# A change to a kernel

A Trainium2 kernel in raw Bass for eight cores. Each change is traced through the code before it is run; then its result is given, and at the end why.

## The inputs

From the reference program:

~~~python
kernel_name = 'mk_decoder_postln_d2_seqx_r8_d0ede3'
~~~

The reference program's inputs, by name, type and shape, before any split over the cores:

~~~text
x: float32 [16, 64, 512]
ctx_4096: float32 [16, 64, 512]
L0_attn_weight_qkv: float32 [6144, 512]
L0_attn_weight_proj: float32 [512, 4096]
L0_xattn_Wq: float32 [512, 512]
L0_xattn_bq: float32 [512]
L0_xattn_Wk: float32 [512, 512]
L0_xattn_bk: float32 [512]
L0_xattn_Wv: float32 [512, 512]
L0_xattn_bv: float32 [512]
L0_xattn_interference: float32 [16, 4, 4]
L0_xattn_amp: float32 [1]
L0_xattn_Wo: float32 [512, 512]
L0_xattn_bo: float32 [512]
L0_ffn_W_base: float32 [512, 512]
L0_ffn_b_base: float32 [512]
L0_ffn_W_router: float32 [8, 512]
L0_ffn_b_router: float32 [8]
L0_ffn_lora_A: float32 [8, 512, 16]
L0_ffn_lora_B: float32 [8, 16, 512]
L1_attn_Wq: float32 [4096, 512]
L1_attn_Wk: float32 [1024, 512]
L1_attn_Wv: float32 [1024, 512]
L1_attn_Wo: float32 [512, 4096]
L1_xattn_Wq: float32 [512, 512]
L1_xattn_bq: float32 [512]
L1_xattn_Wk: float32 [512, 128]
L1_xattn_bk: float32 [128]
L1_xattn_Wv: float32 [512, 128]
L1_xattn_bv: float32 [128]
L1_xattn_Wo: float32 [512, 512]
L1_xattn_bo: float32 [512]
L1_ffn_router_w: float32 [512, 16]
L1_ffn_router_b: float32 [16]
L1_ffn_router_bias: float32 [16]
L1_ffn_ew1: float32 [16, 512, 128]
L1_ffn_eb1: float32 [16, 128]
L1_ffn_ew2: float32 [16, 512, 128]
L1_ffn_eb2: float32 [16, 128]
L1_ffn_ew3: float32 [16, 128, 512]
L1_ffn_eb3: float32 [16, 512]
L1_ffn_sw1: float32 [512, 256]
L1_ffn_sb1: float32 [256]
L1_ffn_sw2: float32 [512, 256]
L1_ffn_sb2: float32 [256]
L1_ffn_sw3: float32 [256, 512]
L1_ffn_sb3: float32 [512]
~~~

## The kernel

This version passes the check below. Parts that the changes do not touch are left out, as marked.

~~~python
from contextlib import ExitStack
import numpy as np
import concourse.bass as bass
from concourse import mybir
F32 = mybir.dt.float32
F32R = mybir.dt.float32r
ALU = mybir.AluOpType
ACT = mybir.ActivationFunctionType
AX = mybir.AxisListType
CORES = 8
P = 128
SEQ_A, SEQ_B, DM = 16, 64, 512
BATCHES = SEQ_A // CORES
KC = DM // P
GROUPS, QPG, HD = 8, 4, 128
HEADS = GROUPS * QPG
SB = SEQ_B
# ... lines 18 to 30 left out
def wait(engine, semaphore, value):
    if value > 0:
        engine.wait_ge(semaphore, value)
# ... lines 34 to 41 left out
class WeightStream:
# ... lines 43 to 72 left out
    def high(self, act, n):
# ... lines 74 to 77 left out
        self.nc.scalar.copy(self.w_hi[:, m % SPLIT_SLOTS, 0:w], self.raw[:, n % RAW_SLOTS, 0:w]).then_inc(self.hi_done, 1)
# ... lines 79 to 83 left out
    def ready(self, pe, n):
        if n in self.split_at:
            pe.wait_ge(self.lo_done, self.split_at[n] + 1)
        else:
            self.arrived(pe, n)
# ... lines 89 to 91 left out
    def columns(self, n, start, stop):
        return self.raw[:, n % RAW_SLOTS, start:stop]
class Core:
    def __init__(self, nc, ctx, d):
        self.nc, self.d = nc, d
        sb = lambda name, shape, dt=F32: ctx.enter_context(nc.sbuf_tensor(name, shape, dt))
        self.stream = WeightStream(nc, ctx, d["weights"])
        self.x = sb("x", [P, DM])
        self.xT = sb("xT", [P, KC, P])
        self.ident = sb("ident", [P, P])
        self.ctx_raw = sb("ctx_raw", [P, KC, P])
        self.bank = ctx.enter_context(nc.psum_tensor("banks", [P, 8, 512], F32))
        self.sem = lambda name: nc.alloc_semaphore(name=name)
        self.norm_semaphores = [self.sem("norm_" + name) for name in Norm.NAMES]
        self.cross_semaphores = [self.sem("cross_" + name) for name in CrossAttention.NAMES]
        self.still = sb("still", [P, P])
# ... lines 108 to 112 left out
    def project(self, pe, out, blocks, n, start=True, stop=True, source=None, chunks=range(KC)):
        x = self.xT if source is None else source
        per_block = KC // len(blocks)
        for k in chunks:
            if k % per_block == 0:
                self.stream.ready(pe, blocks[k // per_block])
            col = k % per_block * n
            mm = pe.matmul(out, x[:, k, :], self.stream.columns(blocks[k // per_block], col, col + n),
                           start=start and k == 0, stop=stop and k == KC - 1, skip_group_check=True)
        return mm
# ... lines 123 to 127 left out
class Norm:
    CHAIN = 6
    HALF = DM // 2
    NAMES = ("step", "dev_done", "normed", "turned", "x_front_done", "x_back_done")
    def __init__(self, core, ctx, name, i, out_bank, turn_banks, out_done):
        self.core, self.nc, self.i = core, core.nc, i
        sb = lambda n, shape: ctx.enter_context(core.nc.sbuf_tensor(f"{name}_{n}", shape, F32))
# ... lines 135 to 140 left out
    def rows(self, dve):
# ... lines 142 to 147 left out
        nc.vector.tensor_scalar(self.neg_half[:], self.mv[:, 1:2], -0.5, -0.5 * EPS, ALU.mult, ALU.add).then_inc(self.step, 1)
        dve.wait_ge(self.dev_done, self.i + 1)
        nc.vector.reciprocal(self.rstd[:], self.dev[:]).then_inc(self.step, 1)
# ... lines 151 to 154 left out
        nc.vector.scalar_tensor_tensor(out=self.rstd[:], in0=self.newton[:], scalar=1.5, in1=self.rstd[:],
                                       op0=ALU.add, op1=ALU.mult).then_inc(self.step, 1)
# ... lines 157 to 161 left out
    def root(self, act, after=None):
# ... lines 163 to 168 left out
    def turn(self, pe):
        for h in range(2):
            pe.wait_ge(self.normed, 2 * self.i + h + 1)
            for k in range(KC // 2):
                col = h * self.HALF + k * P
                mm = pe.transpose(self.turn_banks[h][:, k * P:(k + 1) * P], self.core.x[:, col:col + P], self.core.ident[:])
            mm.then_inc(self.turned, 1)
    def front(self, act):
        act.wait_ge(self.turned, 2 * self.i + 1)
        self.nc.scalar.copy(self.halves(self.core.xT, 0), self.turn_banks[0]).then_inc(self.x_front_done, 1)
    def back(self, dve):
        dve.wait_ge(self.turned, 2 * self.i + 2)
        self.nc.vector.tensor_copy(self.halves(self.core.xT, 1), self.turn_banks[1]).then_inc(self.x_back_done, 1)
    def ready(self, pe):
        pe.wait_ge(self.x_front_done, self.i + 1)
        pe.wait_ge(self.x_back_done, self.i + 1)
class Constants:
    def __init__(self, core, ctx, name, widths, rows={}):
        self.d = {n: core.d[f"{name}_{n}"] for n in widths}
        self.rows = rows
# ... lines 189 to 199 left out
class ColumnAttention:
    def __init__(self, core, ctx):
        self.core, self.nc = core, core.nc
        sb = lambda name, shape, dt=F32, where=ctx: where.enter_context(core.nc.sbuf_tensor(f"l0a_{name}", shape, dt))
# ... lines 204 to 207 left out
        self.top, self.total, self.inv = [sb(n, [P, QUARTERS, QUARTER_PAIRS]) for n in ("top", "total", "inv")]
# ... lines 209 to 225 left out
        self.wq, self.wk = {}, {}
# ... lines 227 to 234 left out
        self.rows = [block(BLOCK, (self.averaged[5], 2 * (i + 1))) for i in range(JS // 2)]
        self.wv, self.wo = [], {}
# ... lines 237 to 243 left out
    def sync(self, sp):
        core, d = self.core, self.core.d
        sp.dma_start(core.xT[:].rearrange("p k n -> p (k n)"), d["xqT"]).then_inc(self.xq_loaded, 16)
# ... lines 247 to 249 left out
        sp.dma_start(core.ident[:], d["ident"]).then_inc(core.ident_loaded, 16)
# ... lines 251 to 253 left out
        sp.dma_start(core.ctx_raw[:].rearrange("p k n -> p (k n)"), d["ctxT"]).then_inc(core.ctx_loaded, 16)
    def prob_bank(self, q):
        return (4, 5, 0, 1)[q]
    def tensor(self, pe):
        core, bank, stream = self.core, self.core.bank, self.core.stream
        def query(g):
            wait(pe, self.qT_lo_done, g - 1)
            per_block = KC // len(self.wq[g])
            for k in range(KC):
# ... lines 263 to 265 left out
                for h in range(QPG):
                    col = k % per_block * DM + h * HD
                    mm = pe.matmul(bank[:, g % 2, h * P:(h + 1) * P], stream.columns(n, col, col + HD), core.xT[:, k, :],
                                   start=k == 0 and h == 0, stop=k == KC - 1, skip_group_check=True)
            mm.then_inc(self.q_done, 1)
        def absorb(g):
            pe.wait_ge(self.qT_lo_done, g + 1)
            stream.ready(pe, self.wk[g // 2])
            for c in range(KC):
                wait(pe, (self.qk_even_done, self.qk_odd_done)[c % 2], 2 * (g - 1) + c // 2 + 1)
                col = g % 2 * DM + c * P
                w_hi, w_lo = stream.halves(self.wk[g // 2], col, col + P)
                three_pass(pe, bank[:, 4 + c, :], w_hi, w_lo, self.qT_hi[:, g % 2], self.qT_lo[:, g % 2], True, True).then_inc(self.absorbed, 1)
        def scores(q, j):
            wait(pe, self.masked, q - 1)
# ... lines 281 to 289 left out
        def turn_scores(q):
# ... lines 291 to 293 left out
            wait(pe, self.shifted, q - 1)
# ... lines 295 to 297 left out
        def turn_probs(q):
            pe.wait_ge(self.prob_ready, q + 1)
# ... lines 300 to 303 left out
        def average(j):
# ... lines 305 to 308 left out
            for c in (2, 3, 0, 1):
                for r in range(2):
                    b, rows = 4 + 2 * (c // 2) + r, slice(64 * r, 64 * (r + 1))
                    if c % 2 == 0:
                        wait(pe, self.u_back_done if c == 2 else self.u_front_done, 2 * (j - 1) + r + 1)
                    col = j % 2 * DM + c * P
                    mm = pe.matmul(bank[:, b, c % 2 * 2 * P:(c % 2 + 1) * 2 * P], stream.columns(self.rows[j // 2], col, col + P)[rows],
                                   self.pbd[rows, j].rearrange("p i n -> p (i n)"), start=True, stop=True,
                                   skip_group_check=True, tile_position=(64 * r, 0))
                    if c % 2 == 1:
                        mm.then_inc(self.averaged[b], 1)
        def values(g):
            wait(pe, self.o_lo_done, g - 1)
            if g % 2 == 0:
                stream.ready(pe, self.wv[g // 2])
            for n, k in enumerate((2, 3, 0, 1)):
                if g == 0 and k % 2 == 0:
                    pe.wait_ge(self.u_back_done if k == 2 else self.u_front_done, 2 * JS)
                col = g % 2 * DM + k * P
# ... lines 328 to 387 left out
    def next_outputs(self, g):
        blocks = [n for pair in self.wo.values() for n in pair]
        return blocks[2:3] if g == 0 else blocks[2 * g + 1:2 * g + 3]
    def scalar(self, act):
        nc, bank, stream = self.nc, self.core.bank, self.core.stream
        def read_absorbed(g):
            for c in (1, 3):
                act.wait_ge(self.absorbed, KC * g + c + 1)
                nc.scalar.copy(*self.absorbed_keys(g, c)).then_inc(self.qk_odd_done, 1)
        for g in range(GROUPS):
            act.wait_ge(self.q_done, g + 1)
            wait(act, self.absorbed, KC * (g - 1))
            nc.scalar.copy(self.qT_hi[:, g % 2], bank[:, g % 2, :]).then_inc(self.qT_hi_done, 1)
# ... lines 401 to 408 left out
        def read_probs(q):
            act.wait_ge(self.prob_turned, q + 1)
            nc.scalar.copy(*self.diagonal(q, 0))
            nc.scalar.copy(*self.diagonal(q, 1)).then_inc(self.pbd_front_done, 1)
        def read_averages(j):
            for r in range(2):
                act.wait_ge(self.averaged[4 + r], j + 1)
                nc.scalar.copy(*self.averages(j, 0, r)).then_inc(self.u_front_done, 1)
# ... lines 417 to 429 left out
        for g in range(GROUPS):
            act.wait_ge(self.o_done, g + 1)
            wait(act, self.out_done, 2 * (g - 1))
            nc.scalar.copy(*self.by_row(self.oT_hi, g)).then_inc(self.o_hi_done, 1)
# ... lines 434 to 436 left out
        nc, bank, stream = self.nc, self.core.bank, self.core.stream
# ... lines 438 to 451 left out
    def vector_softmax(self, dve):
        nc, bank = self.nc, self.core.bank
        def mask_scores(q):
            dve.wait_ge(self.scores_done, q + 1)
            wait(dve, self.scores_turned, q - 1)
            nc.vector.tensor_tensor(self.sT[:, q % 2], bank[:, q % 2, 0:2 * P].rearrange("p (j n) -> p j n", j=2),
                                    bcast(self.mask[:], 1, 2), ALU.add).then_inc(self.masked, 1)
# ... lines 459 to 464 left out
        def row_totals(q):
            dve.wait_ge(self.exp_done, q + 1)
            nc.vector.tensor_reduce(self.total[:, q], self.prob[:, q], AX.X, ALU.add).then_inc(self.total_done, 1)
            dve.wait_ge(self.total_done, q + 1)
            nc.vector.reciprocal(self.inv[:, q], self.total[:, q]).then_inc(self.inv_done, 1)
# ... lines 470 to 502 left out
        nc, stream = self.nc, self.core.stream
# ... lines 504 to 511 left out
    def gpsimd(self, pool):
        nc = self.nc
        nc.gpsimd.memset(self.core.eps[:], EPS).then_inc(self.core.eps_set, 1)
        nc.gpsimd.memset(self.pbd[:], 0.0).then_inc(self.zeroed, 1)
        for q in range(QUARTERS):
# ... lines 517 to 524 stand in the diff
    def __init__(self, core, ctx, name, mixed, before, small, mix=None):
        self.core, self.nc, self.mixed, self.before, self.small, self.mix = core, core.nc, mixed, before, small, mix
        self.unit_rows = 32 if mixed else 64
        self.places = 0 if mixed else 4
        self.W, self.U, self.D = DM // self.unit_rows // 2, P // self.unit_rows, 8 if mixed else 16
        if mixed:
            self.D = 1
# ... lines 532 to 538 stand in the diff
        self.Vmask = sb("Vmask", [P, 2, 2 * DM + 5 * self.D])
        self.prob = sb("prob", [P, 4, 8, SB])
        self.probT = sb("probT", [P, 2, 4, P])
        self.top, self.total, self.inv = [sb(n, [P, 4, 8]) for n in ("top", "total", "inv")]
        self.oT = sb("oT", [P, KC, P])
        self.row_mask, self.unit_mask, self.bo = small["row_mask"], small["unit_mask"], small["bo"]
        self.biases = small["biases"][:].rearrange("p (i c) -> p i c", i=3)
        if mixed:
# ... lines 547 to 554 stand in the diff
        self.once, self.past, self.norm = (1, 0, 0) if mixed else (2, DM // 32 // 2, 3)
        block = core.stream.block
        self.wk = [block(BLOCK, (self.k_done, self.once)) for _ in range(2)]
        self.wv = [block(BLOCK, (self.v_done, self.once)) for _ in range(2)] if mixed else [block(KC * P, (self.v_done, self.once))]
        self.wq = [block(BLOCK, (self.q_done, self.once)) for _ in range(2)]
        self.wo = [block(BLOCK, (self.out_done, self.once)) for _ in range(2)]
# ... lines 561 to 578 stand in the diff
        pe.wait_ge(self.kT_done, self.once)
        for c in range(KC):
            mm = pe.matmul(bank[:, 0, c * P:(c + 1) * P], self.mix[:, c, :], self.KT[:, c, :], start=True, stop=True, skip_group_check=True)
        mm.then_inc(self.k_mixed, 1)
    def mix_values(self, pe):
        bank = self.core.bank
        pe.wait_ge(self.vT_done, self.once)
# ... lines 586 to 595 stand in the diff
        def scores(w):
            wait(pe, self.shifted, self.past + w - 3)
            pe.wait_ge(self.q_ready, self.places + w // 2 + 1)
            for i in range(2):
                place, _, c = self.unit(w, i)
                for b in range(2):
                    mm = pe.matmul(bank[b * SB:(b + 1) * SB, w % 4, i * 4 * SB:(i + 1) * 4 * SB],
                                   self.Qunit[:, c, place, b * SB:(b + 1) * SB], self.Kmask[:, c, :, b * SB:(b + 1) * SB],
                                   start=True, stop=True, skip_group_check=True)
            mm.then_inc(self.scores_done, 1)
        def turn_probs(w):
            pe.wait_ge(self.prob_ready, self.past + w + 1)
            wait(pe, self.probT_ready, self.past + w)
            for i in range(4):
                mm = pe.transpose(pP[:, i * P:(i + 1) * P], self.prob[:, w % 4, 2 * i:2 * i + 2, :].rearrange("p a b -> p (a b)"), core.ident[:])
            mm.then_inc(self.prob_turned, 1)
        def attend(w):
            pe.wait_ge(self.probT_ready, self.past + w + 1)
            if w == 0:
                pe.wait_ge(self.v_masked, self.once)
            for i in range(2):
                _, r, c = self.unit(w, i)
                for b in range(2):
                    for pair in range(2):
                        col = pair * DM + c * P
                        mm = pe.matmul(pO[r, c, b * SB:(b + 1) * SB], self.Vmask[:, b, col + r.start:col + r.stop],
# ... lines 622 to 636 stand in the diff
            mm.then_inc(self.q_mixed, 1)
        pe.wait_ge(self.k_ready, self.once)
        pe.wait_ge(self.qT_done, self.once)
        for w in range(3):
            scores(w)
            if w == 0 and self.mixed:
# ... lines 643 to 650 left out
                attend(w - 1)
        attend(self.W - 1)
        pe.wait_ge(self.q_ready, self.places + self.U)
        pe.wait_ge(self.x_biased, self.once)
# ... lines 655 to 669 stand in the diff
        if self.mixed:
            act.wait_ge(self.k_mixed, self.once)
            keys = bank[:, 0, :].rearrange("p (c n) -> p c n", c=KC)
        else:
            act.wait_ge(self.kT_done, self.once)
            keys = self.KT[:]
        for m in range(4):
            ins = nc.scalar.activation(self.Kmask[:, :, m, :], keys, ACT.Copy, scale=self.row_mask[:, m:m + 1])
        ins.then_inc(self.k_ready, 1)
    def scalar_values(self, act):
        nc = self.nc
        act.wait_ge(self.zeroed, self.once)
        act.wait_ge(*((self.v_mixed, self.once) if self.mixed else (self.v_read, self.once)))
        for b in range(2):
            for m2 in range(2):
                ins = nc.scalar.copy(*self.masked_v(b, m2))
        ins.then_inc(self.v_masked, 1)
    def masked_v(self, b, m2):
        D, width = self.D, DM + 2 * self.D
        rows = self.Vmask[m2 * SB:(m2 + 1) * SB, b, D * m2:D * m2 + 2 * width]
        to = rows.rearrange("p (pair q) -> p pair q", pair=2)[:, :, 0:DM].rearrange("p pair (k r) -> p pair k r", r=4 * D)
        if self.mixed:
            v = self.core.bank[b * SB:(b + 1) * SB, 6, :]
            src = v.rearrange("p (k pair m d) -> p pair k m d", pair=2, m=2, d=D)[:, :, :, m2]
        else:
            v = self.v_rows[b * SB:(b + 1) * SB, 0:P]
            src = v.rearrange("p (k d) -> p k d", d=D).unsqueeze(1).broadcast_to([SB, 2, P // D, D])
# ... lines 697 to 704 stand in the diff
        def read_probT(w):
            act.wait_ge(self.prob_turned, self.past + w + 1)
            wait(act, self.av_done, self.past + w - 1)
            nc.scalar.copy(self.probT[:, w % 2].rearrange("p i n -> p (i n)"), bank[:, 4, :]).then_inc(self.probT_ready, 1)
        def exponent(w):
            act.wait_ge(self.shifted, self.past + w + 1)
# ... lines 711 to 715 left out
            if w + 3 < self.W:
                exponent(w + 3)
        act.wait_ge(self.av_done, self.past + self.W)
        nc.scalar.copy(self.oT[:].rearrange("p c n -> p (c n)"), bank[:, 6, :]).then_inc(self.o_done, 1)
# ... lines 720 to 730 stand in the diff
        if self.mixed:
            nc.vector.tensor_scalar(self.inter, self.inter, self.amp[:, 0:1], 0.1, ALU.mult, ALU.mult).then_inc(self.mix_step, 1)
            dve.wait_ge(self.mix_step, 1)
            for c in range(KC):
                nc.vector.tensor_tensor(self.mix[:, c, :].rearrange("p (h j) -> p h j", j=4), bcast(self.same[:], 2, 4),
                                        bcast(self.inter[:, c], 1, 32), ALU.mult).then_inc(self.mix_step, 1)
                dve.wait_ge(self.mix_step, 2 + 2 * c)
                nc.vector.tensor_tensor(self.mix[:, c, :], self.mix[:, c, :], core.ident[:], ALU.add).then_inc(self.mix_step, 1)
    def add_bias(self, to, b, i):
        return self.nc.vector.tensor_tensor(to[:], self.core.bank[:, b, :].rearrange("p (c n) -> p c n", c=KC),
# ... lines 741 to 751 stand in the diff
            dve.wait_ge(self.qT_done, self.once)
            queries = self.QT[:]
        for place in range(self.U):
            nc.vector.tensor_scalar(self.Qunit[:, :, place, :], queries, self.unit_mask[:, place:place + 1], None,
                                    ALU.mult).then_inc(self.q_ready, 1)
        def soften(ahead, behind):
            if ahead is not None:
                scores = bank[:, ahead % 4, :].rearrange("p (u k) -> p u k", u=8)
                dve.wait_ge(self.scores_done, self.past + ahead + 1)
                nc.vector.tensor_reduce(self.top[:, ahead % 4], scores, AX.X, ALU.max).then_inc(self.top_done, 1)
# ... lines 762 to 776 stand in the diff
        nc, core, stream = self.nc, self.core, self.core.stream
        pool.wait_ge(*self.before)
        nc.gpsimd.memset(self.Vmask[:], 0.0).then_inc(self.zeroed, 1)
        pool.wait_ge(*self.small.loaded)
        pool.wait_ge(*norm_before.rows_turned)
        nc.gpsimd.tensor_tensor(core.x[:], core.x[:], self.bo[:], ALU.add).then_inc(self.x_biased, 1)
        for w in range(self.W):
            pool.wait_ge(self.inv_done, self.past + w + 1)
            nc.gpsimd.tensor_tensor(self.prob[:, w % 4], self.prob[:, w % 4], bcast(self.inv[:, w % 4], 2, SB),
                                    ALU.mult).then_inc(self.prob_ready, 1)
class LowRankExperts:
    def __init__(self, core, ctx, name, before, small):
        self.core, self.nc, self.before, self.small = core, core.nc, before, small
        sb = lambda n, shape, dt=F32: ctx.enter_context(core.nc.sbuf_tensor(f"{name}_{n}", shape, dt))
# ... lines 791 to 803 left out
    def tensor(self, pe):
        core, bank, stream = self.core, self.core.bank, self.core.stream
        core.project(pe, bank[:, 0, 0:2 * P], self.w_low, 2 * P).then_inc(self.low_rank_done, 1)
        core.project(pe, bank[:, 7, :], self.w_base, DM, stop=False).then_inc(self.base_done, 1)
# ... lines 808 to 810 left out
        pe.transpose(bank[:, 1, 0:P], self.hw[:], core.ident[:]).then_inc(self.hw_turned, 1)
        pe.wait_ge(self.hwT_done, 1)
        stream.ready(pe, self.w_up)
        pe.matmul(bank[:, 7, :], self.hwT[:], stream.columns(self.w_up, 0, DM), start=False, stop=True,
                  skip_group_check=True).then_inc(self.out_done, 1)
    def scalar(self, act):
        nc, bank = self.nc, self.core.bank
        act.wait_ge(self.hw_turned, 1)
        nc.scalar.copy(self.hwT[:], bank[:, 1, 0:P]).then_inc(self.hwT_done, 1)
    def vector(self, dve):
        nc, bank = self.nc, self.core.bank
# ... lines 822 to 827 left out
        link(1, nc.vector.tensor_tensor(self.z[:], logits, self.router_bias[:], ALU.add))
        link(2, nc.vector.max(self.top[:], self.z[:]))
        link(3, nc.vector.tensor_scalar(self.run[:, 0:1], self.top[:, 0:1], -1.0, None, ALU.add))
        for k in range(1, E0):
            link(k + 3, nc.vector.tensor_tensor(self.run[:, k:k + 1], self.run[:, k - 1:k], self.top[:, k:k + 1], ALU.add))
# ... lines 833 to 837 left out
    def gpsimd(self, pool, norm_before):
        nc, core = self.nc, self.core
        pool.wait_ge(*self.small.loaded)
        pool.wait_ge(*norm_before.rows_turned)
        nc.gpsimd.tensor_tensor(core.x[:], core.x[:], self.base_bias[:], ALU.add).then_inc(self.x_biased, 1)
class RowAttention:
    NQK = (QPG + 1) * P
    def __init__(self, core, ctx, before, small):
        self.core, self.nc, self.before, self.small = core, core.nc, before, small
        sb = lambda name, shape, dt=F32: ctx.enter_context(core.nc.sbuf_tensor(f"l1a_{name}", shape, dt))
# ... lines 848 to 853 left out
        self.top, self.total, self.inv = [sb(n, [P, 2, QPG]) for n in ("top", "total", "inv")]
# ... lines 855 to 862 left out
        self.wq, self.wkv, self.wo = {}, {}, {}
# ... lines 864 to 873 left out
    def tensor(self, pe, cross):
        core, bank, stream = self.core, self.core.bank, self.core.stream
        def project(g):
            to, n = self.projected(g), self.NQK
            before = {1: 0, 2: 1}.get(g, g)
            wait(pe, self.rope_read, before)
            wait(pe, self.v_done, before)
            for k in range(KC):
                if k % 2 == 0:
                    stream.ready(pe, self.wq[g][k // 2])
                for h in range(QPG):
                    col = k % 2 * DM + h * HD
                    mm = pe.matmul(to[:, h * P:(h + 1) * P], stream.columns(self.wq[g][k // 2], col, col + HD), core.xT[:, k, :],
                                   start=k == 0 and h == 0, stop=k == KC - 1, skip_group_check=True)
                if k % 2 == 1:
                    mm.then_inc(self.wq_used, 1)
            stream.ready(pe, self.wkv[g])
            for k in range(KC):
                col = k * 2 * HD
                pe.matmul(to[:, n - P:n], stream.columns(self.wkv[g], col, col + HD), core.xT[:, k, :],
                          start=k == 0, stop=k == KC - 1, skip_group_check=True)
                mm = pe.matmul(to[:, n:n + HD], core.xT[:, k, :], stream.columns(self.wkv[g], col + HD, col + 2 * HD),
                               start=False, stop=k == KC - 1, skip_group_check=True)
            mm.then_inc(self.proj_done, 1)
        def scores(g):
            pe.wait_ge(self.rope_done, g + 1)
            wait(pe, self.shifted, g)
            pe.matmul(bank[:, 4, 0:QPG * SB].rearrange("p (h n) -> p h n", h=QPG), self.ident_r[:], bcast(self.mask_r[:], 1, QPG),
                      start=True, stop=False, skip_group_check=True)
            for h in range(QPG):
                for b in range(2):
                    mm = pe.matmul(bank[b * SB:(b + 1) * SB, 4, h * SB:(h + 1) * SB],
                                   self.qkT[:, g % 2, h * P + b * SB:h * P + (b + 1) * SB],
                                   self.qkT[:, g % 2, QPG * P + b * SB:QPG * P + (b + 1) * SB],
                                   start=False, stop=h == QPG - 1, skip_group_check=True)
            mm.then_inc(self.scores_done, 1)
        def turn_probs(g):
            pe.wait_ge(self.prob_ready, g + 1)
            wait(pe, self.probT_done, g)
            for j in range(2):
                mm = pe.transpose(bank[:, 5, j * P:(j + 1) * P], self.prob[:, g % 2, 2 * j:2 * j + 2, :].rearrange("p a b -> p (a b)"),
                                  core.ident[:])
            mm.then_inc(self.prob_turned, 1)
        def attend(g):
            pe.wait_ge(self.probT_done, g + 1)
            pe.wait_ge(self.v_done, max(g + 1, 2))
            wait(pe, self.o_lo_done, g)
            for b in range(2):
                for odd in range(2):
                    rows = slice(odd * SB, (odd + 1) * SB)
                    to = bank[:, 2 + odd, 0:2 * P].rearrange("p (j b n) -> p j b n", j=2, b=2)[:, :, b, :]
                    mm = pe.matmul(to, self.v[rows, g % 3, odd ^ b, :], self.probT[rows, g % 2, :, b * SB:(b + 1) * SB],
                                   start=b == 0, stop=True, skip_group_check=True, tile_position=(odd * SB, 0))
                    if b == 1:
                        mm.then_inc(self.av_done, 1)
        def output(g, halves=range(2)):
            pe.wait_ge(self.o_lo_done, g + 1)
            for half in halves:
                stream.ready(pe, self.wo[g][half])
# ... lines 933 to 937 left out
        project(0)
        project(1)
        pe.wait_ge(self.mask_rounded, 1)
        for g in range(GROUPS):
            scores(g)
            if g + 2 < GROUPS:
                project(g + 2)
            elif g + 2 == GROUPS:
                pe.wait_ge(self.rope_read, GROUPS)
                pe.wait_ge(self.v_done, GROUPS)
                cross.project_keys(pe)
# ... lines 949 to 952 left out
            if g == GROUPS - 1:
                output(g - 1, [1])
                cross.project_values(pe)
# ... lines 956 to 963 stand in the diff
    def scalar(self, act, cross):
        nc, bank, stream = self.nc, self.core.bank, self.core.stream
        def read_v(g):
            act.wait_ge(self.rope_read, g + 1)
            wait(act, self.av_done, 2 * (g - 2))
            v = self.projected(g)[:, self.NQK:self.NQK + HD]
            nc.scalar.copy(self.v[:, g % 3, 0, :], v)
            nc.scalar.copy(self.v[0:SB, g % 3, 1, :], v[SB:P])
            nc.scalar.copy(self.v[SB:P, g % 3, 1, :], v[0:SB]).then_inc(self.v_done, 1)
        def read_attended(g):
            act.wait_ge(self.av_done, 2 * (g + 1))
            wait(act, self.out_done, 2 * (g - 1))
            nc.scalar.copy(*self.attended(self.oT_hi, g)).then_inc(self.o_hi_done, 1)
        act.wait_ge(*self.small.loaded)
        nc.scalar.copy(self.mask_r[:], self.small["mask"][:])
        nc.scalar.copy(self.ident_r[:], self.core.ident[:]).then_inc(self.mask_rounded, 1)
        read_v(0)
        read_v(1)
        for g in range(GROUPS):
            if g > 0:
                read_attended(g - 1)
            act.wait_ge(self.shifted, g + 1)
# ... lines 986 to 993 stand in the diff
            if g + 2 < GROUPS:
                read_v(g + 2)
        read_attended(GROUPS - 1)
    def attended(self, oT, g):
        return oT[:, g % 2].rearrange("p (j o) n -> p o j n", o=2), self.core.bank[:, 2:4, 0:2 * P].rearrange("p o (j n) -> p o j n", j=2)
    def vector(self, dve, cross):
        nc, bank, stream = self.nc, self.core.bank, self.core.stream
        mid, times = HD // 2, 2 * (QPG + 1)
        def rope(g):
            dve.wait_ge(self.proj_done, g + 1)
            wait(dve, self.rope_done, g - 1)
# ... lines 1005 to 1016 left out
        for g in range(GROUPS):
# ... lines 1018 to 1023 left out
            wait(dve, self.prob_turned, g - 1)
            nc.vector.tensor_tensor(self.prob[:, g % 2], scores, bcast(self.top[:, g % 2], 2, SB), ALU.subtract).then_inc(self.shifted, 1)
            dve.wait_ge(self.exp_done, g + 1)
            nc.vector.tensor_reduce(self.total[:, g % 2], self.prob[:, g % 2], AX.X, ALU.add).then_inc(self.total_done, 1)
            dve.wait_ge(self.total_done, g + 1)
            wait(dve, self.prob_ready, g - 1)
            nc.vector.reciprocal(self.inv[:, g % 2], self.total[:, g % 2]).then_inc(self.inv_done, 1)
# ... lines 1031 to 1035 left out
    def gpsimd(self, pool):
        nc = self.nc
        def rope_add(g):
            pool.wait_ge(self.rope_read, g + 1)
            wait(pool, self.scores_done, g - 1)
            nc.gpsimd.tensor_tensor(self.qkT[:, g % 2], self.by_cos[:, g % 2], self.by_sin[:, g % 2], ALU.add).then_inc(self.rope_done, 1)
        rope_add(0)
        rope_add(1)
        for g in range(GROUPS):
            pool.wait_ge(self.inv_done, g + 1)
            nc.gpsimd.tensor_tensor(self.prob[:, g % 2], self.prob[:, g % 2], bcast(self.inv[:, g % 2], 2, SB),
                                    ALU.mult).then_inc(self.prob_ready, 1)
            if g + 2 < GROUPS:
                rope_add(g + 2)
class RoutedExperts:
    STEPS = 1 + E1 // QUAD
    def __init__(self, core, ctx, name, before, small):
        self.core, self.nc, self.before, self.small = core, core.nc, before, small
        sb = lambda n, shape, dt=F32: ctx.enter_context(core.nc.sbuf_tensor(f"{name}_{n}", shape, dt))
# ... lines 1055 to 1077 left out
    def columns(self, s):
        return (slice(0, 2 * P), 2 * P) if s == 0 else (slice(2 * P + (s - 1) * DM, 2 * P + s * DM), DM)
    def tensor(self, pe):
        core, bank, stream = self.core, self.core.bank, self.core.stream
        def hidden(s):
            wait(pe, self.a1_done, s - 1)
            wait(pe, self.a2_done, s - 1)
            if s == 0:
                core.project(pe, bank[:, 0, :], self.w12[0], DM).then_inc(self.h_done, 2)
            else:
                core.project(pe, bank[:, s % 2, :], self.w12[s][0:2], DM).then_inc(self.h_done, 1)
                core.project(pe, bank[:, 2 + s % 2, :], self.w12[s][2:4], DM).then_inc(self.h_done, 1)
        def turn_hidden(s):
            pe.wait_ge(self.hid_done, s + 1)
            wait(pe, self.hT_done, s - 1)
# ... lines 1093 to 1105 left out
        core.project(pe, bank[:, 6, 0:P], self.wr, P).then_inc(self.r_done, 1)
# ... lines 1107 to 1109 left out
        for s in range(self.STEPS):
# ... lines 1111 to 1114 left out
            if s == 0:
# ... lines 1116 to 1118 left out
                pe.transpose(bank[0:E1, 6, P:2 * P], self.gate[:], core.ident[:]).then_inc(self.gate_turned, 1)
# ... lines 1120 to 1123 left out
    def scalar(self, act):
        nc, bank = self.nc, self.core.bank
        act.wait_ge(self.step, 3)
        nc.scalar.activation(self.score[:], self.score[:], ACT.Exp).then_inc(self.exp_done, 1)
        for s in range(self.STEPS):
# ... lines 1129 to 1132 left out
            wait(act, self.y_done, s - 1)
            nc.scalar.copy(self.hT[:, s % 2, 0:n], bank[:, 4 + s % 2, 0:n]).then_inc(self.hT_done, 1)
            if s == 1:
                act.wait_ge(self.gate_turned, 1)
                nc.scalar.copy(self.gateT[:], bank[0:E1, 6, P:2 * P]).then_inc(self.gateT_read, 1)
    def vector(self, dve):
        nc, bank = self.nc, self.core.bank
# ... lines 1140 to 1152 left out
        def biased(s):
            col, n = self.columns(s)
            h1, h2 = (bank[:, 0, 0:n], bank[:, 0, n:2 * n]) if s == 0 else (bank[:, s % 2, :], bank[:, 2 + s % 2, :])
            dve.wait_ge(self.h_done, 2 * s + 2)
            wait(dve, self.hid_done, s - 1)
            nc.vector.tensor_tensor(self.a1[:, s % 2, 0:n], h1, self.b1[:, col], ALU.add).then_inc(self.a1_done, 1)
            nc.vector.tensor_tensor(self.a2[:, s % 2, 0:n], h2, self.b2[:, col], ALU.add).then_inc(self.a2_done, 1)
        def product(s):
            dve.wait_ge(self.silu_done, s + 1)
            dve.wait_ge(self.a2_done, s + 1)
            wait(dve, self.h_turned, s - 1)
# ... lines 1164 to 1190 left out
        link(nc.vector.tensor_tensor(grouped(self.masked), grouped(self.masked), bcast(self.gmax[:], 2, E1 // G1), ALU.add))
# ... lines 1192 to 1199 left out
    def gpsimd(self, pool, norm_before):
        nc, core = self.nc, self.core
        pool.wait_ge(*self.small.loaded)
        pool.wait_ge(*norm_before.rows_turned)
        nc.gpsimd.tensor_tensor(core.x[:], core.x[:], self.sb3[:], ALU.add).then_inc(self.x_biased, 1)
def build(nc, d, out):
    with ExitStack() as ctx:
        core = Core(nc, ctx, d)
        cross_widths = {"biases": 3 * KC, "row_mask": 4, "bo": DM}
        small_x0 = Constants(core, ctx, "x0", {**cross_widths, "unit_mask": 4, "inter": KC * 4, "amp": 1, "same": 32})
        mix = ctx.enter_context(nc.sbuf_tensor("x0_mix", [P, KC, P], F32))
# ... lines 1211 to 1215 left out
        small_x1 = Constants(core, ctx, "x1", {**cross_widths, "unit_mask": 2, "v_bias": P})
        small_f1 = Constants(core, ctx, "f1", {"b1": 2 * P + E1 * P, "b2": 2 * P + E1 * P, "b3": DM, "sb3": DM, "r_bias": E1,
                                               "s_bias": E1, "before": E1 * E1}, rows={"b3": E1})
        with ExitStack() as c1:
            cross0 = CrossAttention(core, c1, "x0", True, attn0.last, small_x0, mix)
        norm_x0 = Norm(core, ctx, "norm_x0", 1, 7, (5, 6), cross0.last)
        with ExitStack() as c2:
            ffn0 = LowRankExperts(core, c2, "f0", cross0.last, small_f0)
# ... lines 1224 to 1234 left out
        stream = core.stream
        with nc.Block() as block:
# ... lines 1237 to 1252 left out
            @block.tensor
            def _(pe):
                attn0.tensor(pe)
                cross0.project_keys(pe)
# ... lines 1257 to 1263 stand in the diff
                norm_x0.turn(pe)
                core.busy(pe, 0, 3)
                norm_x0.ready(pe)
                ffn0.tensor(pe)
                core.busy(pe, 4, 11)
                norm_f0.turn(pe)
                core.busy(pe, 4, 3)
                norm_f0.ready(pe)
                attn1.tensor(pe, cross1)
                core.busy(pe, 2, 11)
                norm_a1.turn(pe)
                core.busy(pe, 2, 3)
                norm_a1.ready(pe)
                cross1.tensor(pe)
                core.busy(pe, 0, 11)
                norm_x1.turn(pe)
                core.busy(pe, 0, 3)
                norm_x1.ready(pe)
                ffn1.tensor(pe)
            @block.scalar
# ... lines 1284 to 1292 stand in the diff
                ffn0.scalar(act)
                norm_f0.root(act, ACT.Exp)
                norm_f0.front(act)
# ... lines 1296 to 1306 left out
            def _(dve):
                attn0.vector_queries(dve)
                attn0.vector_softmax(dve)
                cross0.build_mix(dve)
                attn0.vector_values(dve)
                norm_a0.rows(dve)
                norm_a0.back(dve)
                cross0.vector_context(dve)
                cross0.vector(dve)
                norm_x0.rows(dve)
                norm_x0.back(dve)
                ffn0.vector(dve)
                norm_f0.rows(dve)
# ... lines 1320 to 1322 left out
                norm_a1.rows(dve)
                norm_a1.back(dve)
                cross1.vector(dve)
                norm_x1.rows(dve)
                norm_x1.back(dve)
                ffn1.vector(dve)
                norm_f1.rows(dve)
            @block.gpsimd
            def _(pool):
                attn0.gpsimd(pool)
                cross0.gpsimd(pool, norm_a0)
# ... lines 1334 to 1348 left out
def _weight_blocks(n):
    blocks = []
    w = n["L0_attn_weight_qkv"].reshape(GROUPS, QPG + 2, HD, DM)
    for g in range(GROUPS):
        if g == 0:
            blocks += np.split(w[g, 0:QPG].reshape(DM, DM).T, KC)
            continue
        queries = _halves(w[g, 0:QPG].reshape(DM, DM).T)
        blocks += [queries[0], side(w[g - 1, QPG], w[g, QPG]), queries[1]] if g % 2 else queries
# ... lines 1358 to 1366 left out
def _later_blocks(n):
    blocks = []
# ... lines 1369 to 1401 left out
def _constants():
# ... lines 1403 to 1405 left out
    inv = 1.0 / 500000.0 ** (np.arange(0, HD, 2, dtype=np.float32) / HD)
# ... lines 1407 to 1464 left out
def kernel(**inputs):
# ... lines 1466 to 1474 left out
    rows = [res["out_0_dram"].reshape(BATCHES, SEQ_B, DM) for res in r.results]
    return np.concatenate(rows, axis=0)
~~~

## The check

Each version is built for the chip and then run in the instruction-level simulator with its race detector on. The run must end, and the outputs must be finite and agree with the reference within bounds. A version can fail by a data race, a semaphore race, a deadlock, NaN or inf, wrong values, a read of memory that it has not written, or a refusal by the build. The simulator fills memory that was never written with NaN and refuses most reads of bytes that still belong to an earlier tile.

## Change 1, to the kernel above

~~~diff
--- before.py
+++ after.py
@@ -517,8 +517,7 @@
             pool.wait_ge(self.inv_done, q + 1)
             nc.gpsimd.tensor_tensor(self.prob[:, q], self.prob[:, q], bcast(self.inv[:, q], 2, PAIR_KEYS), ALU.mult).then_inc(self.prob_ready, 1)
 class CrossAttention:
-    NAMES = ("mix_step", "k_done", "v_done", "q_done", "k_read", "v_read", "q_read", "k_turned",
-             "v_turned", "q_turned", "kT_done", "vT_done", "qT_done", "k_mixed", "v_mixed", "q_mixed", "k_ready",
+    NAMES = ("mix_step", "k_done", "v_done", "q_done", "v_read", "kT_done", "vT_done", "qT_done", "k_mixed", "v_mixed", "q_mixed", "k_ready",
              "q_ready", "zeroed", "v_masked", "scores_done", "top_done", "shifted", "exp_done", "total_done",
              "inv_done", "prob_ready", "prob_turned", "probT_ready", "av_done", "o_done", "out_done",
              "x_biased")
@@ -532,7 +531,7 @@
         self.scale = float(8 if mixed else 16) ** -0.5
         sb = lambda n, shape, dt=F32: ctx.enter_context(core.nc.sbuf_tensor(f"{name}_{n}", shape, dt))
         self.NV = DM if mixed else P
-        self.k_rows, self.v_rows, self.q_rows = [sb(n, [P, DM]) for n in ("k_rows", "v_rows", "q_rows")]
+        self.v_rows = sb("v_rows", [P, P])
         self.KT, self.VT, self.QT = [sb(n, [P, KC, P]) for n in ("KT", "VT", "QT")]
         self.Kmask = sb("Kmask", [P, KC, 4, P])
         self.Qunit = sb("Qunit", [P, KC, self.U, P])
@@ -547,8 +546,7 @@
             self.inter, self.amp, self.same = small["inter"][:].rearrange("p (c j) -> p c j", c=KC), small["amp"], small["same"]
         else:
             self.v_bias = small["v_bias"]
-        (self.mix_step, self.k_done, self.v_done, self.q_done, self.k_read, self.v_read, self.q_read,
-         self.k_turned, self.v_turned, self.q_turned, self.kT_done, self.vT_done, self.qT_done, self.k_mixed, self.v_mixed,
+        (self.mix_step, self.k_done, self.v_done, self.q_done, self.v_read, self.kT_done, self.vT_done, self.qT_done, self.k_mixed, self.v_mixed,
          self.q_mixed, self.k_ready, self.q_ready, self.zeroed, self.v_masked, self.scores_done, self.top_done, self.shifted,
          self.exp_done, self.total_done, self.inv_done, self.prob_ready, self.prob_turned, self.probT_ready, self.av_done,
          self.o_done, self.out_done, self.x_biased) = core.cross_semaphores
@@ -561,18 +559,27 @@
         self.last = (self.out_done, self.once)
     def unit(self, w, i):
         return w // 2, slice(w // 2 * self.unit_rows, (w // 2 + 1) * self.unit_rows), 2 * (w % 2) + i
+    def project_turned(self, pe, b, blocks, source, chunks=range(KC)):
+        for k in chunks:
+            if k % 2 == 0:
+                self.core.stream.ready(pe, blocks[k // 2])
+            for f in range(KC):
+                col = k % 2 * DM + f * P
+                mm = pe.matmul(self.core.bank[:, b, f * P:(f + 1) * P], self.core.stream.columns(blocks[k // 2], col, col + P),
+                               source[:, k, :], start=k == 0 and f == 0, stop=k == KC - 1, skip_group_check=True)
+        return mm
     def project_keys(self, pe):
         core = self.core
         pe.wait_ge(core.ctx_loaded, 16)
-        core.project(pe, core.bank[:, 0, :], self.wk, DM, source=core.ctx_raw).then_inc(self.k_done, 1)
+        self.project_turned(pe, 0, self.wk, core.ctx_raw).then_inc(self.k_done, 1)
     def project_values(self, pe, chunks=range(KC)):
         core, bank = self.core, self.core.bank
-        mm = core.project(pe, bank[:, 1, 0:self.NV], self.wv, self.NV, source=core.ctx_raw, chunks=chunks)
+        if self.mixed:
+            mm = self.project_turned(pe, 1, self.wv, core.ctx_raw, chunks)
+        else:
+            mm = core.project(pe, bank[:, 1, 0:self.NV], self.wv, self.NV, source=core.ctx_raw, chunks=chunks)
         if chunks[-1] == KC - 1:
             mm.then_inc(self.v_done, 1)
-    def turn_keys(self, pe):
-        pe.wait_ge(self.k_read, self.once)
-        self.turn(pe, 4, self.k_rows).then_inc(self.k_turned, 1)
     def mix_keys(self, pe):
         bank = self.core.bank
         pe.wait_ge(self.mix_step, 1 + 2 * KC)
@@ -586,10 +593,6 @@
         for c in range(KC):
             mm = pe.matmul(bank[:, 6, c * P:(c + 1) * P], self.VT[:, c, :], self.mix[:, c, :], start=True, stop=True, skip_group_check=True)
         mm.then_inc(self.v_mixed, 1)
-    def turn(self, pe, b, rows):
-        for c in range(KC):
-            mm = pe.transpose(self.core.bank[:, b, c * P:(c + 1) * P], rows[:, c * P:(c + 1) * P], self.core.ident[:])
-        return mm
     def tensor(self, pe):
         core, bank = self.core, self.core.bank
         pP, pO = bank[:, 4, :], bank[:, 6, :].rearrange("p (c n) -> p c n", c=KC)
@@ -622,15 +625,9 @@
                                        self.probT[:, w % 2, 2 * i + pair, b * SB:(b + 1) * SB],
                                        start=pair == 0, stop=pair == 1, skip_group_check=True, tile_position=(0, r.start))
             mm.then_inc(self.av_done, 1)
-        core.project(pe, bank[:, 2, :], self.wq, DM).then_inc(self.q_done, 1)
+        self.project_turned(pe, 2, self.wq, core.xT).then_inc(self.q_done, 1)
         if self.mixed:
             self.mix_keys(pe)
-        pe.wait_ge(self.kT_done, self.once)
-        pe.wait_ge(self.q_read, self.once)
-        self.turn(pe, 4, self.q_rows).then_inc(self.q_turned, 1)
-        if self.mixed:
-            pe.wait_ge(self.v_read, self.once)
-            self.turn(pe, 5, self.v_rows).then_inc(self.v_turned, 1)
             pe.wait_ge(self.qT_done, self.once)
             for c in range(KC):
                 mm = pe.matmul(bank[:, 7, c * P:(c + 1) * P], self.mix[:, c, :], self.QT[:, c, :], start=True, stop=True, skip_group_check=True)
@@ -655,15 +652,6 @@
         core.residual(pe, bank[:, 7, :], True)
         pe.wait_ge(self.o_done, self.once)
         core.project(pe, bank[:, 7, :], self.wo, DM, start=False, source=self.oT).then_inc(self.out_done, 1)
-    def scalar_keys_rows(self, act):
-        nc, bank = self.nc, self.core.bank
-        act.wait_ge(self.k_done, self.once)
-        nc.scalar.copy(self.k_rows[:], bank[:, 0, :]).then_inc(self.k_read, 1)
-    def scalar_value_rows(self, act):
-        nc, bank = self.nc, self.core.bank
-        if self.mixed:
-            act.wait_ge(self.v_done, self.once)
-            nc.scalar.copy(self.v_rows[:], bank[:, 1, :]).then_inc(self.v_read, 1)
     def scalar_keys(self, act):
         nc, bank, stream = self.nc, self.core.bank, self.core.stream
         act.wait_ge(*self.small.loaded)
@@ -697,8 +685,6 @@
         return to[:, :, :, 0:D], src
     def scalar(self, act):
         nc, core, bank, stream = self.nc, self.core, self.core.bank, self.core.stream
-        act.wait_ge(self.q_done, self.once)
-        nc.scalar.copy(self.q_rows[:], bank[:, 2, :]).then_inc(self.q_read, 1)
         if self.mixed:
             self.scalar_keys(act)
             self.scalar_values(act)
@@ -720,11 +706,13 @@
     def vector_context(self, dve):
         nc, bank = self.nc, self.core.bank
         dve.wait_ge(*self.small.loaded)
-        if not self.mixed:
-            dve.wait_ge(self.v_done, self.once)
-            nc.vector.tensor_tensor(self.v_rows[:, 0:P], bank[:, 1, 0:P], self.v_bias[:], ALU.add).then_inc(self.v_read, 1)
-        dve.wait_ge(self.k_turned, self.once)
-        self.add_bias(self.KT, 4, 0).then_inc(self.kT_done, 1)
+        dve.wait_ge(self.k_done, self.once)
+        self.add_bias(self.KT, 0, 0).then_inc(self.kT_done, 1)
+        dve.wait_ge(self.v_done, self.once)
+        if self.mixed:
+            self.add_bias(self.VT, 1, 1).then_inc(self.vT_done, 1)
+        else:
+            nc.vector.tensor_tensor(self.v_rows[:], bank[:, 1, 0:P], self.v_bias[:], ALU.add).then_inc(self.v_read, 1)
     def build_mix(self, dve):
         nc, core = self.nc, self.core
         dve.wait_ge(*self.small.loaded)
@@ -741,11 +729,9 @@
                                             bcast(self.biases[:, i], 2, P), ALU.add)
     def vector(self, dve):
         nc, core, bank = self.nc, self.core, self.core.bank
-        dve.wait_ge(self.q_turned, self.once)
-        self.add_bias(self.QT, 4, 2).then_inc(self.qT_done, 1)
+        dve.wait_ge(self.q_done, self.once)
+        self.add_bias(self.QT, 2, 2).then_inc(self.qT_done, 1)
         if self.mixed:
-            dve.wait_ge(self.v_turned, self.once)
-            self.add_bias(self.VT, 5, 1).then_inc(self.vT_done, 1)
             dve.wait_ge(self.q_mixed, self.once)
             queries = bank[:, 7, :].rearrange("p (c n) -> p c n", c=KC)
         else:
@@ -762,15 +748,15 @@
             if behind is not None:
                 dve.wait_ge(self.exp_done, self.past + behind + 1)
                 nc.vector.tensor_reduce(self.total[:, behind % 4], self.prob[:, behind % 4], AX.X, ALU.add).then_inc(self.total_done, 1)
+            if behind is not None:
+                dve.wait_ge(self.total_done, self.past + behind + 1)
+                wait(dve, self.prob_ready, self.past + behind - 3)
+                nc.vector.reciprocal(self.inv[:, behind % 4], self.total[:, behind % 4]).then_inc(self.inv_done, 1)
             if ahead is not None:
                 dve.wait_ge(self.top_done, self.past + ahead + 1)
                 wait(dve, self.prob_turned, self.past + ahead - 3)
                 nc.vector.tensor_tensor(self.prob[:, ahead % 4], scores, bcast(self.top[:, ahead % 4], 2, SB),
                                         ALU.subtract).then_inc(self.shifted, 1)
-            if behind is not None:
-                dve.wait_ge(self.total_done, self.past + behind + 1)
-                wait(dve, self.prob_ready, self.past + behind - 3)
-                nc.vector.reciprocal(self.inv[:, behind % 4], self.total[:, behind % 4]).then_inc(self.inv_done, 1)
         for w in range(self.W + 1):
             soften(w if w < self.W else None, w - 1 if w > 0 else None)
     def gpsimd(self, pool, norm_before):
@@ -956,8 +942,6 @@
             turn_probs(g)
             if 1 <= g < GROUPS - 1:
                 output(g - 1, [1])
-            if g == GROUPS - 1:
-                cross.turn_keys(pe)
             attend(g)
         core.busy(pe, 6, 5)
         output(GROUPS - 1)
@@ -986,8 +970,6 @@
             nc.scalar.activation(self.prob[:, g % 2], self.prob[:, g % 2], ACT.Exp, scale=float(HD) ** -0.5).then_inc(self.exp_done, 1)
             for n in self.wo[g]:
                 stream.high(act, n)
-            if g == GROUPS - 2:
-                cross.scalar_keys_rows(act)
             act.wait_ge(self.prob_turned, g + 1)
             wait(act, self.av_done, 2 * (g - 1))
             nc.scalar.copy(self.probT[:, g % 2].rearrange("p j n -> p (j n)"), bank[:, 5, 0:2 * P]).then_inc(self.probT_done, 1)
@@ -1257,7 +1239,6 @@
                 cross0.project_values(pe, range(KC // 2))
                 norm_a0.turn(pe)
                 cross0.project_values(pe, range(KC // 2, KC))
-                cross0.turn_keys(pe)
                 norm_a0.ready(pe)
                 cross0.tensor(pe)
                 core.busy(pe, 0, 11)
@@ -1284,9 +1265,7 @@
             def _(act):
                 attn0.scalar(act)
                 norm_a0.root(act, ACT.Exp)
-                cross0.scalar_keys_rows(act)
                 norm_a0.front(act)
-                cross0.scalar_value_rows(act)
                 cross0.scalar(act)
                 norm_x0.root(act)
                 norm_x0.front(act)
~~~

### Trace

1. The diff, hunk by hunk.
 - `NAMES` loses `k_read`, `q_read`, `k_turned`, `v_turned`, `q_turned`; `v_read` stays.
 - `k_rows` and `q_rows` go; `v_rows` becomes `[P, P]`.
 - The unpacking of `core.cross_semaphores` loses the same five names.
 - `project_turned` is new. It serves keys (bank 0), mixed values (bank 1) and queries (bank 2). `turn_keys` and `turn` go.
 - `tensor` loses the transposes into banks 4 and 5 and the waits on `kT_done`, `q_read`, `v_read`.
 - `scalar_keys_rows`, `scalar_value_rows` and the `q_rows` copy go from ScalarE.
 - `vector_context` reads bank 0, then bank 1, giving `kT_done` and either `vT_done` or `v_read`.
 - `vector` reads bank 2 for `QT`; the mixed `VT` read has moved.
 - `soften` takes the reciprocal before the subtraction.
 - The calls to the removed methods go from `RowAttention` and from the block.

2. Names. The new list counts 28: `mix_step` to `q_done` (4), `v_read` (5), `kT_done`, `vT_done`, `qT_done` (8), three `*_mixed` (11), `k_ready`, `q_ready`, `zeroed`, `v_masked` (15), `scores_done` to `inv_done` (21), `prob_ready` to `x_biased` (28). The unpacking has the same 28 in the same order. None of the printed remaining lines uses a removed name. Closed.

3. Does `project_turned` compute the transposed projection? The stationary operand is `columns(blocks[k // 2], col, col + P)`, 128 by 128, and the moving one is `source[:, k, :]`, 128 by 128. The result is features by tokens, which is what `add_bias` reads as `(c n)`. At k=0, col is 0, 128, 256, 384; at k=1 it is 512 to 896; k=2 and k=3 repeat this in the second block. `project` with n = DM and two blocks also used columns 0 to 1023, so the range agrees.

4. Do four column ranges accumulate correctly in one bank? `start=k == 0 and f == 0` is true for one matmul. The Trainium skill's PSUM page says that the first such matmul clears the bits of the whole bank and that later ones overwrite where the bit is clear and add where it is set. At k=0, f=1..3 meet clear bits and overwrite; at k=1..3 all four add. For the split call on mixed values, `range(2)` includes the start and `range(2, 4)` does not, and `chunks[-1]` is 3 only in the second, so `v_done` rises once. Closed.

5. Bank 0 of `cross0`. `vector_context` waits `k_done` >= 1, reads bank 0 and gives `kT_done`. The next writer, `mix_keys`, waits `mix_step`, then `pe.wait_ge(self.kT_done, self.once)`, before `k_mixed`. ScalarE reads that bank after `k_mixed`, and `scores(0)` overwrites it after `k_ready`. Ordered.

6. Bank 1 of `cross0`. DVE reads it after `v_done` and gives `vT_done`; `mix_values` waits `self.vT_done`. `scores(1)` writes bank 1 after `qT_done`, which comes from a later DVE instruction than the `VT` read; VectorE's queue is strict FIFO and a same-engine completion is also covered by the `vT_done` wait if `mix_values` stands earlier (its call lies in omitted lines 643 to 650). Suspicion small. Bank 2 is read for `QT` under `q_done`, and `scores(2)` follows the `qT_done` wait. No fault found here.

7. Does the reordered `soften` deadlock? At w=0 only the ahead half runs. At w=1 it takes `exp_done` for 0, total 0, `total_done`, reciprocal 0, then subtraction 1. The reciprocal's `wait(dve, self.prob_ready, self.past + behind - 3)` looks for a unit four earlier, whose `inv_done` was given long before. The subtraction at w=4 waits `prob_turned` >= past+1, supplied by unit 0, whose inverse was taken at w=1. At w=8 only the behind half runs. The removed order carried no needed wait. Closed.

8. Counts across the two layers. `core.cross_semaphores` is created once in `Core` and both instances unpack it, so counts are cumulative: `self.once, ... = (1, ...) if mixed else (2, ...)`. Each counter waited at `self.once` by the second instance must therefore rise once in each instance. `kT_done`: `vector_context` raises it in both, 1 then 2. `qT_done`: both. `k_done`, `v_done`, `q_done`: both. `vT_done` is waited on only in `mix_values` with once = 1. What of `v_read`?

9. Before the change `v_read` rose in `scalar_value_rows` (mixed, "`nc.scalar.copy(self.v_rows[:], bank[:, 1, :]).then_inc(self.v_read, 1)`") and in `vector_context` (not mixed), reaching 2. After it, the mixed branch reads
 `self.add_bias(self.VT, 1, 1).then_inc(self.vT_done, 1)`
 and only the else branch has `.then_inc(self.v_read, 1)`. So `cross0` leaves `v_read` at 0, and `cross1` raises it to 1.

10. Who waits? `scalar_values` has `act.wait_ge(*((self.v_mixed, self.once) if self.mixed else (self.v_read, self.once)))`. For `cross1`, mixed is false and once is 2: the wait is `v_read` >= 2, against a final value of 1. Could an unprinted line raise it? `CrossAttention`'s printed increments of `v_read` are these alone, and a further hidden increment would have made the passing count 3 against the constant 2, letting the passing wait go early; nothing printed suggests one. The removed wait `pe.wait_ge(self.v_read, self.once)` was in the mixed branch, so it gives no relief for `cross1`.

11. Is `scalar_values` reached for `cross1`? Its call lies in omitted lines, but `masked_v` has a branch for unmixed values, and PE's `attend(0)` does `pe.wait_ge(self.v_masked, self.once)` with 2. `v_masked` is 1 after `cross0`, and only `scalar_values` raises it. Either way `attend(0)` of `cross1` cannot pass: without the call the count is 1, with it ScalarE stops first. PE then never reaches `av_done`, `out_done`, or the final norms.

12. Remaining places. `v_rows` at `[P, P]` fits `masked_v`'s `0:P`; SBUF use only falls. Banks 4 and 5 lose writers and readers together. In `attn1`, bank 0 holds the keys from g=6; `cross1`'s next printed writer, `scores`, waits `k_ready`, which follows `kT_done` >= 2. No earlier fault appears.

13. Weighing: the layout change, bank reuse and `soften` order hold in the printed lines. The `v_read` count is wrong on every schedule: the second cross attention waits for 2 and the counter can only be 1. The forecast is that the first layer finishes, ScalarE stops in `cross1`'s `scalar_values`, PE stops at `v_masked`, and the run deadlocks.

Verdict before the run: it deadlocks (chance of passing: 3 in 100).

### Result

The version deadlocked.

~~~text
DeadlockException: Deadlock detected!
simulate(): machine quiescent with 17 timeline(s) still parked — deadlock:
  core 0 I-2058: parked on SemWait { wait: SyncWait { sync_type: semaphore, id: 140, ant_name: Some("cross_prob_ready"), wait_mode: sem_ge_imm, wait_value: Some(9), wait_reg: None }, receive_overhead_ns: 12 }
  core 0 I-2695: parked on SemWait { wait: SyncWait { sync_type: semaphore, id: 123, ant_name: Some("cross_v_read"), wait_mode: sem_ge_imm, wait_value: Some(2), wait_reg: None }, receive_overhead_ns: 8 }
  core 0 I-305: parked on SemWait { wait: SyncWait { sync_type: semaphore, id: 145, ant_name: Some("cross_out_done"), wait_mode: sem_ge_imm, wait_value: Some(2), wait_reg: None }, receive_overhead_ns: 0 }
  core 0 I-3327: parked on SemWait { wait: SyncWait { sync_type: semaphore, id: 137, ant_name: Some("cross_exp_done"), wait_mode: sem_ge_imm, wait_value: Some(9), wait_reg: None }, receive_overhead_ns: 7 }
[cut]
~~~

## Trying a fix

Steps 9 and 10 found it: I-2695 waits `cross_v_read` >= 2, while only `cross1` raises it. I-3327's `exp_done` >= 9 and I-2058's `prob_ready` >= 9 (8 + 0 + 1) follow, before step 11's `v_masked`. The unmixed wait must count 1.

~~~diff
--- before.py
+++ after.py
@@ -668,5 +668,5 @@
         nc = self.nc
         act.wait_ge(self.zeroed, self.once)
-        act.wait_ge(*((self.v_mixed, self.once) if self.mixed else (self.v_read, self.once)))
+        act.wait_ge(*((self.v_mixed, self.once) if self.mixed else (self.v_read, 1)))
         for b in range(2):
             for m2 in range(2):
~~~

Only the second instance now raises and waits for `v_read`, so 1 is exactly the count of its biased value rows, and the wait still orders the `v_rows` write before the masked copies. The other counters waited at `self.once` keep one increment per layer. The remaining risk is a fault in the second cross attention that the deadlock hid, or an unprinted wait on `v_read`; bank reuse and the `soften` order appear sound. Chance of passing: 88 in 100.

The patched version passed the check.

The run confirms that a wait for 1 ends the deadlock; the patched version was not run on a chip. The patch cures the fault and gives up nothing of the change; no printed line needs the same repair. The forecast's "keep one increment per layer" is false of `vT_done`, `k_mixed`, `q_mixed` and `v_mixed`: `cross0` alone raises and waits for these, at `self.once` = 1.

## Why change 1 failed

Shared counters are cumulative, so a wait above the final count never ends. The rule comes from the code and the message. Before the change, an increment of `v_read` in each instance made `self.once` the right count. On a chip the semaphore would also stop at 1, and the Trainium skill's page on hangs lists unsatisfiable semaphore waits as a cause.

The trace in hindsight. The forecast was right, and steps 8 to 10 decided it. One detail of step 13 is false: PE does not stop at `v_masked`. The wait for `cross_prob_ready` 9 is `turn_probs(0)` of `cross1`, and PE parks there; `attend(0)` would in any case wait for `probT_ready`, which ScalarE supplies, before `v_masked`. The message settles what step 11 left to an unprinted call: `cross1` does reach the `v_read` wait. Step 6 left bank 1 partly open because the call of `mix_values` is in left-out lines; the patched version keeps the new bank use and passed, so the simulator raised nothing there. Step 10's guess that no hidden line raises `v_read` is borne out by the wait parked at 2.

To carry over. When a change removes or moves a semaphore increment in a class whose instances share cumulative counters, recount each counter over all instances and compare it with every constant still waited for.
